# A change to a kernel

A Trainium2 kernel in Tile. Each change is traced through the code before it is run; then its result is given, and at the end why.

## The inputs

From the reference program:

~~~python
kernel_name = 'mk_adaln_d1_jaxref_r4_bd4b18'
~~~

The reference program's inputs, by name, type and shape:

~~~text
L0_attn_x: float32 [8, 1024, 256]
L0_attn_A: float32 [256, 256]
L0_attn_B: float32 [256, 256]
L0_attn_C: float32 [256, 256]
L0_attn_gamma: float32 [256]
L0_attn_beta: float32 [256]
L0_ffn_wf: float32 [256, 256]
L0_ffn_uf: float32 [256, 256]
L0_ffn_bf: float32 [256]
L0_ffn_wi: float32 [256, 256]
L0_ffn_ui: float32 [256, 256]
L0_ffn_bi: float32 [256]
L0_ffn_wc: float32 [256, 256]
L0_ffn_uc: float32 [256, 256]
L0_ffn_bc: float32 [256]
L0_ffn_wo: float32 [256, 256]
L0_ffn_uo: float32 [256, 256]
L0_ffn_bo: float32 [256]
L0_ffn_in_c: float32 [256]
L0_c: float32 [8, 256]
L0_wmod: float32 [256, 1536]
~~~

## The kernel

This version passes the check below.

~~~python
from collections import deque
from contextlib import ExitStack
import concourse.bass as bass
import concourse.tile as tile
from concourse import mybir
from concourse.masks import make_identity
from concourse._compat import with_exitstack
F32 = mybir.dt.float32
I32 = mybir.dt.int32
AF = mybir.ActivationFunctionType
ALU = mybir.AluOpType
AX = mybir.AxisListType
PSUM = bass.MemoryType.PSUM
DRAM = bass.MemoryType.DRAM
P = 128
NB = 8
S = 1024
D = 256
KC = D // P
J = 16
L = S // J
WARM = 56
UNIT = 8
GROUP = 16
NGROUP = L // GROUP
TOL = 2.0 ** -20
EPS = 1e-5
FLOOR = 0.25
@with_exitstack
def adaln_kernel(
    ctx: ExitStack,
    tc: tile.TileContext,
    x: bass.AP,
    A: bass.AP,
    B: bass.AP,
    C: bass.AP,
    gamma: bass.AP,
    beta: bass.AP,
    wf: bass.AP,
    uf: bass.AP,
    bf: bass.AP,
    wi: bass.AP,
    ui: bass.AP,
    bi: bass.AP,
    wc: bass.AP,
    uc: bass.AP,
    bc: bass.AP,
    wo: bass.AP,
    uo: bass.AP,
    bo: bass.AP,
    in_c: bass.AP,
    c: bass.AP,
    wmod: bass.AP,
    out: bass.AP,
):
    nc = tc.nc
    ctx.enter_context(tc.manual_schedule())
    const = ctx.enter_context(tc.tile_pool(name="const", bufs=1))
    big = ctx.enter_context(tc.tile_pool(name="big", bufs=1))
    ld = ctx.enter_context(tc.tile_pool(name="ld", bufs=6))
    late = ctx.enter_context(tc.tile_pool(name="late", bufs=1))
    gates_p = ctx.enter_context(tc.tile_pool(name="gates_p", bufs=5))
    cpool = ctx.enter_context(tc.tile_pool(name="cpool", bufs=2))
    small = ctx.enter_context(tc.tile_pool(name="small", bufs=3))
    dram = ctx.enter_context(tc.tile_pool(name="dram", bufs=1, space=DRAM))
    psum = ctx.enter_context(tc.tile_pool(name="psum", bufs=3, space=PSUM))
    def bank(shape, name, tag="mm", bufs=3):
        n = 1
        for v in shape[1:]:
            n *= v
        t = psum.tile([P, 512], F32, tag=tag, name=name, bufs=bufs)[: shape[0], :n]
        if len(shape) == 3:
            t = t.rearrange("p (a b) -> p a b", a=shape[1])
        return t
    def rec_bank(wide=False):
        return bank([P, KC, NB * J], "rec", *(("mm", 3) if wide else ("rec", 2)))
    def load_tile(name):
        return ld.tile([P, 2, D], F32, tag="ld", name=name)
    T = big.tile([P, KC, NB, L * J], F32, name="T")
    H = big.tile([P, KC, NB, L * J], F32, name="H")
    E = big.tile([P, KC, NB, J + 1], F32, name="E")
    def at_step(s):
        return slice(s * J, (s + 1) * J)
    ident = const.tile([P, P], F32, name="ident")
    make_identity(nc, ident)
    mhalf = const.tile([P, 4], F32, name="mhalf")
    nc.gpsimd.memset(mhalf, -0.5)
    ones = const.tile([P, 1], F32, name="ones")
    nc.gpsimd.memset(ones, 1.0)
    nc.gpsimd.memset(E, 0.0)
    wT = {n: const.tile([P, KC, D], F32, name=f"{n}T") for n in
          ("A", "B", "C", "wf", "uf", "wi", "ui", "wc", "uc", "wo", "uo")}
    bias = {n: const.tile([P, KC], F32, name=f"{n}_col") for n in ("bf", "bi", "bc", "in_c")}
    first = {n: const.tile([P, KC], F32, name=f"{n}_first") for n in ("bf", "bi", "bc")}
    bo_bc = const.tile([P, D], F32, name="bo_bc")
    mods = const.tile([P, 4, NB], F32, name="mods")
    gg = const.tile([P, NB, D], F32, name="gg")
    gbeta = const.tile([P, NB, D], F32, name="gbeta")
    gb = const.tile([P, NB, D], F32, name="gb")
    scT = const.tile([P, KC, NB], F32, name="scT")
    scR = const.tile([P, KC, P], F32, name="scR")
    rows = dram.tile([3, NB * D], F32, name="rows")
    h1_rows = dram.tile([NB, S, D], F32, name="h1_rows")
    def unit_rows(t, b, u):
        return t[b].rearrange("(j s) d -> s j d", j=J)[u * UNIT : (u + 1) * UNIT]
    def by_step(t):
        return t.rearrange("b (j s) d -> (b j) s d", j=J)
    def x_place(u):
        spots = {2: (0, 2), 3: (0, 3), 4: (1, 3)}
        if u in (0, 1):
            return [gates_p.tile([P, 2, D], F32, tag="gate", name=f"x{u}") for _ in range(4)]
        if u in spots:
            k, pair = spots[u]
            t = H[:, k, :, pair * 2 * P : (pair + 1) * 2 * P]
        else:
            t = {5: gg, 6: gbeta, 7: gb}[u]
        return [t[:, :4, :], t[:, 4:, :]]
    def load_mod(col, queue):
        w = load_tile(f"wm_{col}")
        queue.dma_start(w, wmod[:, col * D : (col + 1) * D].rearrange("(k p) j -> p k j", p=P))
        return w
    def load_weight(src, name, queue):
        w = load_tile(f"{name}_nat")
        queue.dma_start(w, src.rearrange("(o p) i -> p o i", p=P))
        return w
    def silu_c():
        pair = load_tile("c_sb")
        c_sb, sig = pair[:NB, 0, :], pair[:NB, 1, :]
        nc.scalar.dma_start(c_sb, c)
        return c_sb, sig
    def silu_t(c_sb, sig):
        nc.scalar.activation(sig, c_sb, AF.Sigmoid)
        nc.vector.tensor_tensor(sig, c_sb, sig, ALU.mult)
        ps = bank([P, KC, NB], "scT_ps")
        for k in range(KC):
            nc.tensor.transpose(ps[:, k, :], sig[:, k * P : (k + 1) * P], ident[:NB, :NB])
        nc.scalar.copy(scT, ps)
        nc.vector.tensor_copy(
            scR.rearrange("p k (b j) -> p k b j", b=NB),
            ps.unsqueeze(3).to_broadcast([P, KC, NB, J]),
        )
    def mod_rows(w, i):
        ps = bank([P, D], f"row_ps_{i}", "gate")
        for k in range(KC):
            nc.tensor.matmul(ps, scR[:, k, :], w[:, k, :], start=(k == 0), stop=(k == KC - 1))
        if i == 0:
            nc.scalar.copy(row_mod[:, 0, :], ps)
        else:
            nc.scalar.add(row_mod[:, 1, :], ps, 1.0)
    def mod_cols(w, i, j0):
        ps = bank([P, 2, NB], f"mod_ps_{i}", "gate")
        for o in range(KC):
            for k in range(KC):
                nc.tensor.matmul(
                    ps[:, o, :], w[:, k, o * P : (o + 1) * P], scT[:, k, :],
                    start=(k == 0), stop=(k == KC - 1),
                )
            yield 4
        dst = mods[:, j0 + 2 * i : j0 + 2 * i + 2, :]
        if i == 0:
            nc.scalar.copy(dst, ps)
        else:
            nc.scalar.add(dst, ps, 1.0)
    def gate_rows(wa, wb, gm):
        ps = bank([NB, 2, D], "gate_ps", "gate")
        for g, w in enumerate((wa, wb)):
            for k in range(KC):
                nc.tensor.matmul(
                    ps[:, g, :], scT[:, k, :], w[:, k, :], start=(k == 0), stop=(k == KC - 1)
                )
        sgn, mag = load_tile("sgn")[:NB, :, :], load_tile("mag")[:NB, :, :]
        nc.vector.tensor_scalar(sgn, ps, 0.0, 2.0, ALU.is_ge, ALU.mult)
        nc.vector.tensor_scalar(sgn, sgn, -1.0, None, ALU.add)
        yield
        nc.vector.tensor_tensor(mag, sgn, ps, ALU.mult)
        yield
        nc.vector.scalar_tensor_tensor(mag, mag, FLOOR, sgn, ALU.max, ALU.mult)
        yield
        for i in range(2):
            nc.vector.tensor_tensor(sgn[:, i, :], mag[:, 0, :], gm[:, i, :], ALU.mult)
        for i, src in enumerate((sgn[:, 0, :], sgn[:, 1, :], mag[:, 1, :])):
            nc.sync.dma_start(rows[i].rearrange("(b d) -> b d", b=NB), src)
    def spread(i):
        dst = (gbeta, gg, gb)[i]
        nc.sync.dma_start(dst.rearrange("p b d -> p (b d)"), rows[(1, 0, 2)[i]].partition_broadcast(P))
    def transposed(name, w, tag, copy=None):
        ps = bank([P, KC, D], f"{name}_ps", tag)
        for k in range(KC):
            for o in range(KC):
                nc.tensor.transpose(
                    ps[:, k, o * P : (o + 1) * P], w[:, o, k * P : (k + 1) * P], ident
                )
            yield 2
        (copy or nc.scalar.copy)(wT[name], ps)
    def whole(parts):
        for _ in parts:
            pass
    def first_bias():
        for n, w in (("bf", "uf"), ("bi", "ui"), ("bc", "uc")):
            ps = bank([P, KC], f"{n}_ps", "gate")
            for m in range(KC):
                for k in range(KC):
                    nc.tensor.matmul(
                        ps[:, m : m + 1], wT[w][:, k, m * P : (m + 1) * P],
                        bias["in_c"][:, k : k + 1], start=(k == 0), stop=(k == KC - 1),
                    )
            for m in range(KC):
                nc.scalar.activation(
                    first[n][:, m : m + 1], ps[:, m : m + 1], AF.Identity,
                    bias=bias[n][:, m : m + 1],
                )
            yield 8
    def stats(dst, src, tag):
        st = small.tile([P, 6], F32, tag=f"st{tag}", name=f"st{tag}")
        nc.vector.bn_stats(st, src)
        nc.vector.bn_aggr(dst, st)
    def rstd_of(mv, n, tag):
        v = small.tile([P, n], F32, tag=f"v{tag}", name=f"v{tag}")
        nc.vector.tensor_scalar(v, mv[:, :, 1], EPS, None, ALU.add)
        r = small.tile([P, n], F32, tag=f"r{tag}", name=f"r{tag}")
        nc.gpsimd.tensor_tensor(r, v, mhalf[:, :n], ALU.pow)
        return r
    class FirstNorm:
        def __init__(self, keep=False):
            self.keep, self.tiles, self.ends, self.known, self.tp = keep, [], {}, {}, {}
        def load(self, s0, t):
            n = t.shape[1]
            nc.sync.dma_start(t, by_step(x)[:, s0 : s0 + n, :])
            self.tiles += [(s0 + q, t[:, q, :]) for q in range(n)]
            if self.keep:
                self.ends[s0 + n - 1] = (s0, t)
        def load_unit(self, u):
            for i, t in enumerate(x_place(u)):
                self.load(u * UNIT + i * t.shape[1], t)
        def measure(self, i):
            if i >= len(self.tiles):
                return
            n = 2 if i < 4 else 4
            if i % n == 0:
                self.mv = small.tile([P, 4, 2], F32, tag="mv1", name="mv1")[:, :n, :]
            stats(self.mv[:, i % n, :], self.tiles[i][1], "1")
            if i % n == n - 1:
                r = rstd_of(self.mv, n, "1")
                for q in range(n):
                    self.known[i - i % n + q] = (self.mv[:, q, 0:1], r[:, q : q + 1])
        def shift(self, i):
            if i >= len(self.tiles):
                return
            row, (m, r) = self.tiles[i][1], self.known.pop(i)
            nc.vector.scalar_tensor_tensor(
                row, row, m, row_mod[:, 1, :], ALU.subtract, ALU.mult
            )
            nc.vector.scalar_tensor_tensor(row, row, r, row_mod[:, 0, :], ALU.mult, ALU.add)
            if self.tiles[i][0] in self.ends:
                s0, t = self.ends[self.tiles[i][0]]
                nc.sync.dma_start(by_step(h1_rows)[:, s0 : s0 + t.shape[1], :], t)
        def turn(self, i):
            if i >= len(self.tiles):
                return
            tp = self.tp[i] = bank([P, KC, P], "tp1", "gate")
            for k in range(KC):
                nc.tensor.transpose(
                    tp[:, k, :], self.tiles[i][1][:, k * P : (k + 1) * P], ident
                )
        def place(self, i):
            if i in self.tp:
                nc.scalar.copy(T[:, :, :, at_step(self.tiles[i][0])], split(self.tp.pop(i)))
    def seed_b(s, wide=False):
        ps = rec_bank(wide)
        for k in range(KC):
            for m in range(KC):
                nc.tensor.matmul(
                    ps[:, m, :], wT["B"][:, k, m * P : (m + 1) * P], T[:, k, :, at_step(s)],
                    start=(k == 0 and m == 0), stop=False, skip_group_check=True,
                )
        return ps
    def seed_h(s):
        ps = rec_bank()
        nc.scalar.copy(split(ps), H[:, :, :, at_step(s)])
        return ps
    def split(ps):
        return ps.rearrange("p k (b j) -> p k b j", b=NB)
    def keep_b(ps, s):
        nc.scalar.copy(H[:, :, :, at_step(s)], split(ps))
    def add_a(ps, src):
        for k in range(KC):
            for m in range(KC):
                nc.tensor.matmul(
                    ps[:, m, :], wT["A"][:, k, m * P : (m + 1) * P], src[:, k, :, :],
                    start=False, stop=(k == KC - 1), skip_group_check=True,
                )
    starts, ends = E[:, :, :, 0:J], E[:, :, :, 1 : J + 1]
    class Sweep:
        def __init__(self, keep, direct=0):
            self.keep, self.direct, self.src, self.ps = keep, direct, starts, {}
        def seed(self, s):
            if s < L and s not in self.ps:
                self.ps[s] = seed_b(s) if s < self.direct else seed_h(s)
        def step(self, s):
            ps = self.ps.pop(s)
            add_a(ps, self.src)
            self.seed(s + 1)
            if self.keep:
                dst = H[:, :, :, at_step(s)]
            elif s == L - 1:
                dst = ends
            else:
                dst = split(load_tile("h")[:, :, : NB * J])
            nc.scalar.activation(dst, split(ps), AF.Tanh)
            self.src = dst
    class Behind:
        def __init__(self):
            self.xt, self.py, self.r3, self.po, self.pre, self.o = {}, {}, {}, {}, {}, {}
            self.ct, self.ut, self.h1 = {}, {}, {}
        def at(self, i):
            g, b = divmod(i, NB)
            return g, b, slice(g * 2 * P, (g + 1) * 2 * P)
        def load(self, i):
            g, b, _ = self.at(i)
            for name, to, src in (("xt", self.xt, x), ("h1", self.h1, h1_rows)):
                t = to[i] = load_tile(name)
                for q in range(2):
                    nc.sync.dma_start(t[:, q, :], unit_rows(src, b, 2 * g + q))
        def add_beta(self, i):
            g, b, _ = self.at(i)
            nc.gpsimd.tensor_tensor(
                self.xt[i], self.xt[i],
                gbeta[:, b, :].unsqueeze(1).to_broadcast([P, 2, D]), ALU.add,
            )
        def project(self, i, quads=(0, 1)):
            g, b, _ = self.at(i)
            if 0 in quads:
                self.py[i] = bank([P, 2, D], "py")
            py = self.py[i]
            for q in quads:
                cq = slice((2 * g + q) * P, (2 * g + q + 1) * P)
                for k in range(KC):
                    nc.tensor.matmul(
                        py[:, q, :], H[:, k, b, cq], wT["C"][:, k, :],
                        start=(k == 0), stop=(k == KC - 1),
                    )
        def norms(self, i, between=None):
            g, b, cols = self.at(i)
            py, xt, h1 = self.py.pop(i), self.xt.pop(i), self.h1.pop(i)
            nc.vector.tensor_tensor(py, py, h1, ALU.add)
            mv = small.tile([P, 2, 2], F32, tag="mv2", name="mv2")
            for q in range(2):
                stats(mv[:, q, :], py[:, q, :], "2")
            r = rstd_of(mv, 2, "2")
            for q in range(2):
                nc.vector.scalar_tensor_tensor(
                    T[:, q, b, cols], py[:, q, :], mv[:, q, 0:1], gg[:, b, :],
                    ALU.subtract, ALU.mult,
                )
            mv3 = small.tile([P, 2, 2], F32, tag="mv3", name="mv3")
            for q in range(2):
                nc.vector.scalar_tensor_tensor(
                    H[:, q, b, cols], T[:, q, b, cols], r[:, q : q + 1], xt[:, q, :],
                    ALU.mult, ALU.add,
                )
                stats(mv3[:, q, :], H[:, q, b, cols], "3")
            r3 = rstd_of(mv3, 2, "3")
            if between is not None:
                between()
            nmr = small.tile([P, 2], F32, tag="nmr", name="nmr")
            for q in range(2):
                nc.vector.tensor_scalar(
                    nmr[:, q : q + 1], mv3[:, q, 0:1], r3[:, q : q + 1], -1.0, ALU.mult, ALU.mult
                )
            self.r3[i] = (nmr, r3)
        def second_rows(self, i):
            g, b, cols = self.at(i)
            nmr, r3 = self.r3.pop(i)
            for q in range(2):
                nc.scalar.activation(
                    T[:, q, b, cols], H[:, q, b, cols], AF.Identity,
                    bias=nmr[:, q : q + 1], scale=r3[:, q : q + 1],
                )
        def second(self, i):
            g, b, cols = self.at(i)
            tp = bank([P, KC, 2 * P], "tp2")
            for q in range(2):
                for k in range(KC):
                    nc.tensor.transpose(
                        tp[:, k, q * P : (q + 1) * P],
                        T[:, q, b, g * 2 * P + k * P : g * 2 * P + (k + 1) * P], ident,
                    )
            for k in range(KC):
                nc.scalar.activation(
                    T[:, k, b, cols], tp[:, k, :], AF.Identity,
                    bias=mods[:, k, b : b + 1], scale=mods[:, 2 + k, b : b + 1],
                )
        names = (("i", "wi", "ui", "bi", AF.Sigmoid), ("g", "wc", "uc", "bc", AF.Tanh),
                 ("f", "wf", "uf", "bf", AF.Sigmoid))
        def gates_x(self, i):
            g, b, cols = self.at(i)
            for n, w, u, bs, func in self.names:
                pre = self.pre[i, n] = bank([P, KC, 2 * P], f"p{n}", "gate")
                for m in range(KC):
                    for k in range(KC):
                        nc.tensor.matmul(
                            pre[:, m, :], wT[w][:, k, m * P : (m + 1) * P], T[:, k, b, cols],
                            start=(m == 0 and k == 0), stop=(b == 0 and k == KC - 1),
                            skip_group_check=True,
                        )
        def gates_c(self, i):
            g, b, cols = self.at(i)
            if b == 0:
                self.ct[g] = cpool.tile([P, KC, 2 * P], F32, tag="c", name="ct")
            ct, act = self.ct[g], {}
            for n, w, u, bs, func in self.names:
                pre = self.pre.pop((i, n))
                if b > 0:
                    for m in range(KC):
                        for k in range(KC):
                            nc.tensor.matmul(
                                pre[:, m, :], wT[u][:, k, m * P : (m + 1) * P], ct[:, k, :],
                                start=False, stop=True, skip_group_check=True,
                            )
                act[n] = gates_p.tile([P, KC, 2 * P], F32, tag="gate", name=f"g{n}")
                col = (first if b == 0 else bias)[bs]
                for m in range(KC):
                    nc.scalar.activation(
                        act[n][:, m, :], pre[:, m, :], func, bias=col[:, m : m + 1]
                    )
            nc.gpsimd.tensor_tensor(act["i"], act["i"], act["g"], ALU.mult)
            if b == 0:
                for m in range(KC):
                    nc.vector.scalar_tensor_tensor(
                        ct[:, m, :], act["f"][:, m, :], bias["in_c"][:, m : m + 1],
                        act["i"][:, m, :], ALU.mult, ALU.add,
                    )
            else:
                nc.vector.tensor_tensor(act["f"], act["f"], ct, ALU.mult)
                nc.vector.tensor_tensor(ct, act["f"], act["i"], ALU.add)
        def last_c(self, g):
            ct = self.ct.pop(g)
            pu = bank([P, 2, D], "pu")
            for q in range(2):
                for k in range(KC):
                    nc.tensor.matmul(
                        pu[:, q, :], ct[:, k, q * P : (q + 1) * P], wT["uo"][:, k, :],
                        start=(k == 0), stop=(k == KC - 1),
                    )
            ut = self.ut[g] = late.tile([P, 2, D], F32, tag="ut", name="ut")
            nc.vector.tensor_tensor(ut, pu, bo_bc.unsqueeze(1).to_broadcast([P, 2, D]), ALU.add)
        def out_mm(self, i, tag="mm", split=False):
            g, b, cols = self.at(i)
            po = None
            for q in range(2):
                cq = slice((2 * g + q) * P, (2 * g + q + 1) * P)
                if po is None or split:
                    po = bank([P, 2, D], "po", tag if q == 0 else "mm")
                self.po[i, q] = po
                for k in range(KC):
                    nc.tensor.matmul(
                        po[:, q, :], T[:, k, b, cq], wT["wo"][:, k, :],
                        start=(k == 0), stop=(k == KC - 1),
                    )
        def out_add(self, i):
            g, b, cols = self.at(i)
            po = [self.po.pop((i, q)) for q in range(2)]
            o = self.o[i] = load_tile("o")
            for q in range(2) if po[0] is not po[1] else [slice(0, 2)]:
                src = po[0] if po[0] is po[1] else po[q]
                nc.vector.tensor_tensor(o[:, q], src[:, q], self.ut[g][:, q], ALU.add)
                nc.scalar.activation(o[:, q], o[:, q], AF.Tanh)
        def out_tail(self, i):
            g, b, cols = self.at(i)
            o = self.o.pop(i)
            last = i == NGROUP * NB - 1
            for q in range(2) if last else [slice(0, 2)]:
                row = gb[:, b, :]
                if not last:
                    row = row.unsqueeze(1).to_broadcast([P, 2, D])
                nc.vector.tensor_tensor(o[:, q], o[:, q], row, ALU.mult)
                add = nc.vector if last else nc.gpsimd
                add.tensor_tensor(H[:, q, b, cols], H[:, q, b, cols], o[:, q], ALU.add)
                for h in (q,) if last else range(2):
                    queue = nc.scalar if last and h else nc.sync
                    queue.dma_start(unit_rows(out, b, 2 * g + h), H[:, h, b, cols])
        def run(self, sweep=None, make=None, compare=None):
            n = NGROUP * NB
            lag = 3
            steps = deque(range(GROUP, L)) if sweep is not None else ()
            checks = []
            def step():
                if steps:
                    s = steps.popleft()
                    sweep.step(s)
                    if s == L - 1:
                        checks.append(compare())
            def have(i):
                return 0 <= i < n
            if sweep is None:
                self.load(0)
                self.add_beta(0)
            for t in range(n + lag + NB + 2):
                j, o = t - lag, t - lag - NB
                for check in checks:
                    next(check, None)
                if have(t + 1):
                    self.load(t + 1)
                if have(j):
                    self.gates_c(j)
                early = sweep is not None and t < lag
                if not early:
                    if have(t):
                        self.project(t)
                    step()
                else:
                    step()
                    self.project(t, (0,))
                    step()
                    self.project(t, (1,))
                    self.norms(t)
                    step()
                    if have(t - 1):
                        self.second_rows(t - 1)
                        make(4)
                        self.second(t - 1)
                    make(8 if t < lag - 1 else 99)
                    step()
                if have(j + 1):
                    self.gates_x(j + 1)
                wait = j >= 0 and j % NB == 0
                if have(t - 1) and not early:
                    self.second_rows(t - 1)
                    if not wait:
                        self.second(t - 1)
                last = t == n + lag - 1
                if have(o):
                    if t < n + lag:
                        self.out_mm(o)
                    if wait and have(t - 1):
                        self.second(t - 1)
                    self.out_add(o)
                elif wait and have(t - 1):
                    self.second(t - 1)
                if last:
                    self.out_mm(o + 1, "gate")
                if have(j) and j % NB == NB - 1:
                    self.last_c(j // NB)
                if have(o + 1) and t >= n + lag - 1:
                    if not last:
                        self.out_mm(o + 1, "gate" if t % 2 else "mm", split=o + 2 == n)
                if have(o - 1):
                    self.out_tail(o - 1)
                if have(t) and not early:
                    self.norms(t)
                if have(t + 1):
                    self.add_beta(t + 1)
                if not early:
                    step()
    c_sb, sig = silu_c()
    norm = FirstNorm(True)
    wm = [load_mod(0, nc.scalar), load_mod(1, nc.scalar)]
    x1 = x_place(1)
    norm.load(UNIT, x1[0])
    nat = {n: load_weight(w, n, nc.sync) for n, w in (("B", B), ("A", A))}
    for q in range(1, 4):
        norm.load(UNIT + 2 * q, x1[q])
    for u in range(2, UNIT):
        norm.load_unit(u)
    silu_t(c_sb, sig)
    row_mod = late.tile([P, 2, D], F32, tag="ut", name="row_mod")
    norm.measure(0)
    norm.measure(1)
    for i in range(2):
        mod_rows(wm[i], i)
    whole(transposed("B", nat["B"], "mm", nc.vector.tensor_copy))
    for i in range(2):
        norm.shift(i)
        norm.turn(i)
        norm.place(i)
    norm.measure(2)
    norm.measure(3)
    whole(transposed("A", nat["A"], "mm"))
    def gate_tables():
        wa, wb = load_mod(2, nc.sync), load_mod(5, nc.sync)
        gm = load_tile("gm")[:NB, :, :]
        nc.sync.dma_start(gm[:, 0, :], gamma.partition_broadcast(NB))
        nc.sync.dma_start(gm[:, 1, :], beta.partition_broadcast(NB))
        nc.sync.dma_start(bo_bc, bo.partition_broadcast(P))
        for n, v in (("bf", bf), ("bi", bi), ("bc", bc), ("in_c", in_c)):
            nc.sync.dma_start(bias[n], v.rearrange("(k p) -> p k", p=P))
        yield
        yield
        for _ in gate_rows(wa, wb, gm):
            yield
    def weights():
        todo = [("C", C), ("wi", wi), ("wc", wc), ("wf", wf), (3, None), (4, None),
                ("ui", ui), ("uc", uc), ("uf", uf), (None, None), ("wo", wo), ("uo", uo)]
        ahead, done = deque(), 0
        def fetch():
            while todo and len(ahead) < 4:
                n, w = todo.pop(0)
                if n is None:
                    ahead.append((n, None))
                elif w is None:
                    ahead.append((n, load_mod(n, nc.sync)))
                else:
                    ahead.append((n, load_weight(w, n, nc.sync)))
        fetch()
        yield 0
        while ahead:
            n, w = ahead.popleft()
            done += 1
            if n is None:
                parts = first_bias()
            elif n in (3, 4):
                parts = mod_cols(w, n - 3, 0)
            else:
                parts = transposed(
                    n, w, "gate", nc.vector.tensor_copy if done < 9 else nc.scalar.copy
                )
            yield from parts
            fetch()
    def make(records):
        while records > 0:
            n = next(made, None)
            if n is None:
                return
            records -= n
    tables, made = gate_tables(), weights()
    def ahead(i):
        norm.shift(i + 4)
        norm.measure(i + 8)
    ps = {}
    for i in range(2):
        s = L - WARM + i
        ps[s] = seed_b(s, True)
        keep_b(ps[s], s)
        norm.shift(i + 2)
        norm.turn(i + 2)
        norm.measure(i + 4)
    norm.measure(6)
    norm.measure(7)
    sweep = Sweep(True, direct=L - WARM)
    src = None
    for s in range(L - WARM, L):
        m = s - (L - WARM)
        cur = ps.pop(s)
        if src is not None:
            add_a(cur, src)
        if m == 2 * UNIT:
            norm.load_unit(0)
        src = ends if s == L - 1 else H[:, :, :, at_step(s % (L - WARM))]
        nc.scalar.activation(src, split(cur), AF.Tanh)
        norm.place(m + 2)
        norm.place(m + 3)
        ahead(m)
        if s + 2 < L:
            ps[s + 2] = seed_b(s + 2, True)
            keep_b(ps[s + 2], s + 2)
        else:
            sweep.seed(s + 2 - L)
        norm.turn(m + 4)
        if s >= 33 and s % 3 == 0:
            next(tables, None)
    for _ in tables:
        pass
    behind = Behind()
    for s in range(GROUP):
        sweep.step(s)
        norm.place(WARM + 2 + s)
        norm.place(WARM + 3 + s)
        ahead(WARM + s)
        norm.turn(WARM + 4 + s)
        if s == UNIT:
            for i in range(3):
                spread(i)
        if s == 0:
            next(made)
        if s >= GROUP // 2:
            make(6)
        if s == 10:
            behind.load(0)
            behind.add_beta(0)
    flag = const.tile([1, 1], I32, name="flag")
    def compare():
        diff, near = load_tile("diff"), load_tile("near")
        diff, near = (
            t.rearrange("p k d -> p (k d)")[:, : KC * NB * J].rearrange("p (a j) -> p a j", j=J)
            for t in (diff, near)
        )
        nc.vector.tensor_tensor(
            diff, H[:, :, :, at_step(L - 1)].rearrange("p k b j -> p (k b) j"),
            E[:, :, :, 1:].rearrange("p k b j -> p (k b) j"), ALU.subtract,
        )
        nc.vector.tensor_scalar(near, diff, TOL, None, ALU.is_le)
        nc.vector.scalar_tensor_tensor(near, diff, -TOL, near, ALU.is_ge, ALU.mult)
        count = small.tile([P, 1], F32, tag="count", name="count")
        nc.vector.tensor_reduce(count, near, AX.XY, ALU.add)
        yield
        total = bank([1, 1], "total")
        nc.tensor.matmul(total, count, ones, start=True, stop=True)
        nc.vector.tensor_scalar(flag, total, float(P * KC * NB * J), None, ALU.not_equal)
    behind.run(sweep, make, compare)
    again = nc.values_load(flag[0:1, 0:1], min_val=0, max_val=1)
    with tc.If(again != 0):
        row_mod = late.tile([P, 2, D], F32, tag="ut", name="row_mod")
        for i in range(2):
            mod_rows(load_mod(i, nc.sync), i)
        for u in range(L // UNIT):
            redo = FirstNorm()
            for q in range(0, UNIT, 2):
                redo.load(u * UNIT + q, load_tile("xs"))
            for i in range(UNIT):
                redo.measure(i)
            for i in range(UNIT):
                redo.shift(i)
                redo.turn(i)
                redo.place(i)
            for s in range(u * UNIT, (u + 1) * UNIT):
                keep_b(seed_b(s), s)
        for keep in (False, True):
            with tc.For_i(0, 1 if keep else J - 1, 1):
                again_sweep = Sweep(keep)
                again_sweep.seed(0)
                for s in range(L):
                    again_sweep.step(s)
        Behind().run()
_INS = ['L0_attn_x', 'L0_attn_A', 'L0_attn_B', 'L0_attn_C', 'L0_attn_gamma', 'L0_attn_beta',
        'L0_ffn_wf', 'L0_ffn_uf', 'L0_ffn_bf', 'L0_ffn_wi', 'L0_ffn_ui', 'L0_ffn_bi',
        'L0_ffn_wc', 'L0_ffn_uc', 'L0_ffn_bc', 'L0_ffn_wo', 'L0_ffn_uo', 'L0_ffn_bo',
        'L0_ffn_in_c', 'L0_c', 'L0_wmod']
_OUTS = [((NB, S, D), 'float32')]
def kernel(**inputs):
    import numpy as _np
    import concourse.bacc as _bacc
    import concourse.tile as _tile
    from concourse import mybir as _mybir
    from concourse.bass_utils import run_bass_kernel_spmd as _run
    nc = _bacc.Bacc("TRN2", target_bir_lowering=False, num_devices=1)
    arrays, args = {}, []
    for name in _INS:
        a = _np.ascontiguousarray(inputs[name])
        arrays[f"in_{name}_dram"] = a
        args.append(nc.dram_tensor(f"in_{name}_dram", a.shape, _mybir.dt.from_np(a.dtype), kind="ExternalInput").ap())
    for i, (shape, dtype) in enumerate(_OUTS):
        dt = _mybir.dt.from_np(_np.dtype(dtype))
        args.append(nc.dram_tensor(f"out_{i}_dram", shape, dt, kind="ExternalOutput").ap())
    with _tile.TileContext(nc) as tc:
        adaln_kernel(tc, *args)
    r = _run(nc, [arrays], core_ids=[0])
    got = tuple(r.results[0][f"out_{i}_dram"] for i in range(len(_OUTS)))
    return got[0]
~~~

## The check

Each version is built for the chip and then run in the instruction-level simulator with its race detector on. The run must end, and the outputs must be finite and agree with the reference within bounds. A version can fail by a data race, a semaphore race, a deadlock, NaN or inf, wrong values, a read of memory that it has not written, or a refusal by the build. The simulator fills memory that was never written with NaN and refuses most reads of bytes that still belong to an earlier tile. Tile gives a tile its slot at its first write; tiles of one tag take their slots in the order in which the code first writes them, while other ready work may be reordered; a deadlock over slots is found when the kernel is built.

## Change 1, to the kernel above

~~~diff
--- before.py
+++ after.py
@@ -217,7 +217,7 @@
     def rstd_of(mv, n, tag):
         v = small.tile([P, n], F32, tag=f"v{tag}", name=f"v{tag}")
         nc.vector.tensor_scalar(v, mv[:, :, 1], EPS, None, ALU.add)
-        r = small.tile([P, n], F32, tag=f"r{tag}", name=f"r{tag}")
+        r = small.tile([P, n], F32, tag=f"r{tag}", name=f"r{tag}", bufs=6)
         nc.gpsimd.tensor_tensor(r, v, mhalf[:, :n], ALU.pow)
         return r
     class FirstNorm:
@@ -315,10 +315,13 @@
         def at(self, i):
             g, b = divmod(i, NB)
             return g, b, slice(g * 2 * P, (g + 1) * 2 * P)
-        def load(self, i):
+        def load(self, i, pool=None):
             g, b, _ = self.at(i)
             for name, to, src in (("xt", self.xt, x), ("h1", self.h1, h1_rows)):
-                t = to[i] = load_tile(name)
+                if pool is None:
+                    t = to[i] = load_tile(name)
+                else:
+                    t = to[i] = pool.tile([P, 2, D], F32, tag="gate", name=name)
                 for q in range(2):
                     nc.sync.dma_start(t[:, q, :], unit_rows(src, b, 2 * g + q))
         def add_beta(self, i):
@@ -327,54 +330,51 @@
                 self.xt[i], self.xt[i],
                 gbeta[:, b, :].unsqueeze(1).to_broadcast([P, 2, D]), ALU.add,
             )
-        def project(self, i, quads=(0, 1)):
+        def project(self, i, halves=(0, 1)):
             g, b, _ = self.at(i)
-            if 0 in quads:
-                self.py[i] = bank([P, 2, D], "py")
-            py = self.py[i]
-            for q in quads:
+            py = bank([P, len(halves), D], "py")
+            self.py[i, halves] = py
+            for n, q in enumerate(halves):
                 cq = slice((2 * g + q) * P, (2 * g + q + 1) * P)
                 for k in range(KC):
                     nc.tensor.matmul(
-                        py[:, q, :], H[:, k, b, cq], wT["C"][:, k, :],
+                        py[:, n, :], H[:, k, b, cq], wT["C"][:, k, :],
                         start=(k == 0), stop=(k == KC - 1),
                     )
-        def norms(self, i, between=None):
+        def norms(self, i, halves=(0, 1)):
             g, b, cols = self.at(i)
-            py, xt, h1 = self.py.pop(i), self.xt.pop(i), self.h1.pop(i)
-            nc.vector.tensor_tensor(py, py, h1, ALU.add)
-            mv = small.tile([P, 2, 2], F32, tag="mv2", name="mv2")
-            for q in range(2):
-                stats(mv[:, q, :], py[:, q, :], "2")
-            r = rstd_of(mv, 2, "2")
-            for q in range(2):
+            py, xt, h1 = self.py.pop((i, halves)), self.xt[i], self.h1[i]
+            n = len(halves)
+            nc.vector.tensor_tensor(py, py, h1[:, halves[0] : halves[0] + n, :], ALU.add)
+            mv = small.tile([P, 2, 2], F32, tag="mv2", name="mv2")[:, :n, :]
+            for m in range(n):
+                stats(mv[:, m, :], py[:, m, :], "2")
+            r = rstd_of(mv, n, "2")
+            for m, q in enumerate(halves):
                 nc.vector.scalar_tensor_tensor(
-                    T[:, q, b, cols], py[:, q, :], mv[:, q, 0:1], gg[:, b, :],
+                    T[:, q, b, cols], py[:, m, :], mv[:, m, 0:1], gg[:, b, :],
                     ALU.subtract, ALU.mult,
                 )
-            mv3 = small.tile([P, 2, 2], F32, tag="mv3", name="mv3")
-            for q in range(2):
+            mv3 = small.tile([P, 2, 2], F32, tag="mv3", name="mv3")[:, :n, :]
+            for m, q in enumerate(halves):
                 nc.vector.scalar_tensor_tensor(
-                    H[:, q, b, cols], T[:, q, b, cols], r[:, q : q + 1], xt[:, q, :],
+                    H[:, q, b, cols], T[:, q, b, cols], r[:, m : m + 1], xt[:, q, :],
                     ALU.mult, ALU.add,
                 )
-                stats(mv3[:, q, :], H[:, q, b, cols], "3")
-            r3 = rstd_of(mv3, 2, "3")
-            if between is not None:
-                between()
-            nmr = small.tile([P, 2], F32, tag="nmr", name="nmr")
-            for q in range(2):
+                stats(mv3[:, m, :], H[:, q, b, cols], "3")
+            r3 = rstd_of(mv3, n, "3")
+            nmr = small.tile([P, 2], F32, tag="nmr", name="nmr", bufs=6)[:, :n]
+            for m, q in enumerate(halves):
                 nc.vector.tensor_scalar(
-                    nmr[:, q : q + 1], mv3[:, q, 0:1], r3[:, q : q + 1], -1.0, ALU.mult, ALU.mult
-                )
-            self.r3[i] = (nmr, r3)
+                    nmr[:, m : m + 1], mv3[:, m, 0:1], r3[:, m : m + 1], -1.0, ALU.mult, ALU.mult
+                )
+                self.r3[i, q] = (nmr[:, m : m + 1], r3[:, m : m + 1])
         def second_rows(self, i):
             g, b, cols = self.at(i)
-            nmr, r3 = self.r3.pop(i)
             for q in range(2):
+                nmr, r3 = self.r3.pop((i, q))
                 nc.scalar.activation(
-                    T[:, q, b, cols], H[:, q, b, cols], AF.Identity,
-                    bias=nmr[:, q : q + 1], scale=r3[:, q : q + 1],
+                    T[:, q, b, cols], H[:, q, b, cols], AF.Identity, bias=nmr, scale=r3
                 )
         def second(self, i):
             g, b, cols = self.at(i)
@@ -510,17 +510,19 @@
                     step()
                 else:
                     step()
-                    self.project(t, (0,))
+                    self.project(t, (1,))
+                    self.norms(t, (1,))
                     step()
-                    self.project(t, (1,))
-                    self.norms(t)
+                    make(6)
                     step()
                     if have(t - 1):
                         self.second_rows(t - 1)
-                        make(4)
+                        make(2)
                         self.second(t - 1)
-                    make(8 if t < lag - 1 else 99)
+                    else:
+                        make(6)
                     step()
+                    make(6 if t < lag - 1 else 99)
                 if have(j + 1):
                     self.gates_x(j + 1)
                 wait = j >= 0 and j % NB == 0
@@ -612,7 +614,7 @@
                 parts = mod_cols(w, n - 3, 0)
             else:
                 parts = transposed(
-                    n, w, "gate", nc.vector.tensor_copy if done < 9 else nc.scalar.copy
+                    n, w, "gate", nc.scalar.copy if done < 4 else nc.vector.tensor_copy
                 )
             yield from parts
             fetch()
@@ -672,11 +674,20 @@
                 spread(i)
         if s == 0:
             next(made)
-        if s >= GROUP // 2:
-            make(6)
-        if s == 10:
-            behind.load(0)
+        if s == 5:
+            behind.load(0, gates_p)
+            behind.load(1, gates_p)
             behind.add_beta(0)
+            behind.add_beta(1)
+        if s >= UNIT:
+            if s in (8, 10, 12):
+                behind.project(s // 2 - 4, (0,))
+                behind.norms(s // 2 - 4, (0,))
+            else:
+                make(6)
+        if s == 9:
+            behind.load(2)
+            behind.add_beta(2)
     flag = const.tile([1, 1], I32, name="flag")
     def compare():
         diff, near = load_tile("diff"), load_tile("near")
~~~

### Trace

1. The diff, in its order.
 - `rstd_of`: `r` tags get `bufs=6` in `small`.
 - `Behind.load`: optional `pool`, so `xt`/`h1` may use tag "gate" of `gates_p`.
 - `project`: `halves` replaces `quads`; one "mm" bank per call, key `(i, halves)`.
 - `norms`: works per half on `py`, `mv`, `mv3`, `nmr` (`bufs=6`); still writes `T[:, q, b, cols]` and `H[:, q, b, cols]`; `r3` keyed `(i, q)`.
 - `second_rows`: pops `(i, q)`.
 - `run`, early trips: only half 1 is projected and normed; the `make` calls are redistributed.
 - `weights`: the copy engine choice changes.
 - GROUP loop: loads 0 and 1 with their `add_beta` at s=5; `project`/`norms` of half 0 at s=8, 10, 12; `make(6)` on the other s >= 8; load 2 at s=9.

2. Statistic tiles. `small` tiles `r` hold at most 4 floats, so six of each cost little. For early records, half 0 produces `r3[(0,0)]`, `(1,0)`, `(2,0)` and later half 1 produces `(i,1)`. `second_rows(t - 1)` needs both. Up to five "r3"/"nmr" tiles are alive (three from half 0, then two from half 1 of records 0 and 1), below 6. This closes.

3. Could the "gate" tag of `gates_p` run out? It has 5 slots. The four x0 tiles are indices 56..63 of `norm.tiles`. `ahead(WARM + s)` shifts index 60+s, so index 63 is shifted at s=3, and `norm.turn(WARM + 4 + s)` turns 63 at s=3. That is their last access. At s=5 four tiles are written (xt0, h1_0, xt1, h1_1). The record-1 pair ends at s=10 and the record-0 pair at t=0. `gates_c(0)` asks for slots at t=3. Closed.

4. Does the s=5 load read `h1_rows` before it is stored? Record 0 needs units 0 and 1. Unit 1 is stored in the first trips of the warm loop, and the last pair of unit 0 is stored when index 63 is shifted at s=3. All stores precede the load in the code, and the DRAM tile dependency orders them. Closed.

5. The "ld" tag has 6 slots. `fetch` keeps at most 4 (3 ahead plus the one in work). Load 2 at s=9 adds two, giving 6, and these end at s=12. At t=0 `self.load(t + 1)` still runs and loads record 1 again, then `self.add_beta(t + 1)` adds beta to the fresh tile. `self.xt[1]` is simply replaced, so beta is added once per tile. The count is again 4+2. Closed for space.

6. Who writes `gbeta` before `behind.add_beta(0)` at s=5? The unchanged lines are `if s == UNIT: for i in range(3): spread(i)`, with `UNIT = 8`. `spread(0)` writes `gbeta` at s=8. Before that, `x_place(6)` uses `gbeta` as the landing place of unit 6 (steps 48..55, indices 40..47), shifted by m=43. So at s=5 the tile holds the modulated rows of unit 6. The bytes are written and finite, under the same tile name, so nothing refuses the read. xt0 and xt1 receive x plus unrelated rows, and xt0 is used for both halves of record 0. This is a wrong-value fault. In the old code `add_beta(0)` stood at s=10, behind the spread.

7. What does `behind.project(0, (0,))` read at s=8? It reads `H[:, k, 0, 0:128]` (steps 0..7) and `wT["C"][:, k, :]`. Steps 0..7 have been swept by s=7, so H is written. `gg` is spread earlier in trip s=8, before `norms`, so that read is also ordered.

8. Who writes `wT["C"]`? Only `transposed("C", ...)` inside `weights()`, through `(copy or nc.scalar.copy)(wT[name], ps)`. The generator runs by hand as follows. `next(made)` at s=0 executes `fetch()` and stops at `yield 0`: four natural weights are loaded and no transpose has been issued. `make` is not called in the warm loop. For s=1..7 the condition `s >= UNIT` is false. At s=8 the branch `s in (8, 10, 12)` is taken, so `make` is not called there either. The first `make(6)` is at s=9. It resumes through C's first `yield 2` (k=0) and second (k=1), and on the third `next` issues the C copy and goes on to wi.

9. Could other code have filled `wT["C"]` earlier? `whole(transposed("B", ...))` and the A call write only `wT["B"]` and `wT["A"]`. `make_identity` and the memsets touch `ident`, `mhalf`, `ones` and `E`. The tile has its own name in `const` and no memset. Hence at s=8 all four matmul operands taken from `wT["C"]` (two k's, one half, 256 columns each) are from a tile whose first write comes later in the code. The read stands before the write on every schedule: `manual_schedule` keeps code order only within each engine, but a dependency tracker sees this as a read followed by a write, so it never moves the write ahead.

10. The former code called `make(6)` at s=8, 9, ..., 15 and projected first at t=0 of `run`, so C was complete long before. The changed trip at s=8 is the only moment C is missing: at s=10, `project(1, (0,))` comes after the C copy of s=9.

11. The destination of the early `norms` remains. It writes `H[:, q, b, cols]` with q=0 and `cols` = 0:256, which is plane 0 over steps 0..15 of batch 0, not the first 128 columns. At s=8 steps 9..15 have not been swept; `seed_h(s)` copies their B term from `H[:, :, :, at_step(s)]`. By the end of sweep step 8, `self.seed(9)` has been read, but seeds 10..15 of plane 0, batch 0 are overwritten with output rows. `project(0, (1,))` later also reads `H[:, 0, 0, 128:256]`, likewise clobbered or derived from clobbered seeds. Tile orders these accesses, so no race arises; the numbers are wrong. The same occurs for batches 1 and 2 at s=10 and s=12.

12. Operand legality: `py` views are PSUM on VectorE with one PSUM input, the additions of beta on GpSimd touch only SBUF, and the bank of one half is 256 fp32. The Trainium skill's PSUM page states GpSimd cannot touch PSUM, and no new line does so. The changed copies in `weights` read PSUM on ScalarE or VectorE, both allowed.

13. Weighing. Three faults are certain on every schedule: `add_beta` with a stale `gbeta` at s=5, the read of unwritten `wT["C"]` at s=8, and the overwritten H seeds from s=8 on. The first and third give only finite wrong results that show at the final comparison. The second is met during the run, or already when the tile is placed, since it has no slot before its first write. The forecast is therefore a read of memory that was never written, at `project(0, (0,))` in trip s=8.

Verdict before the run: it reads memory that it has not written, or goes out of bounds (chance of passing: 2 in 100).

### Result

The version read memory that it had not written, or went out of bounds.

~~~text
RuntimeError: Attempt to read data for sbuf tensor CT_98 (id: 14) accessed memory that's uninitialized
~~~

## Trying a fix

Step 8 found it: `CT_98` is `wT["C"]`, named by `f"{n}T"`; `project(0, (0,))` at s=8 precedes the first `make(6)`. The repair must supply C first, and also mend step 6's early `add_beta` and step 11's overwritten `H`.

~~~diff
--- before.py
+++ after.py
@@ -357,10 +357,11 @@
                 )
             mv3 = small.tile([P, 2, 2], F32, tag="mv3", name="mv3")[:, :n, :]
+            dst = T if halves == (0,) else H
             for m, q in enumerate(halves):
                 nc.vector.scalar_tensor_tensor(
-                    H[:, q, b, cols], T[:, q, b, cols], r[:, m : m + 1], xt[:, q, :],
+                    dst[:, q, b, cols], T[:, q, b, cols], r[:, m : m + 1], xt[:, q, :],
                     ALU.mult, ALU.add,
                 )
-                stats(mv3[:, m, :], H[:, q, b, cols], "3")
+                stats(mv3[:, m, :], dst[:, q, b, cols], "3")
             r3 = rstd_of(mv3, n, "3")
             nmr = small.tile([P, 2], F32, tag="nmr", name="nmr", bufs=6)[:, :n]
@@ -513,4 +514,5 @@
                     self.project(t, (1,))
                     self.norms(t, (1,))
+                    nc.vector.tensor_copy(H[:, 0, t, : 2 * P], T[:, 0, t, : 2 * P])
                     step()
                     make(6)
@@ -670,5 +672,5 @@
         ahead(WARM + s)
         norm.turn(WARM + 4 + s)
-        if s == UNIT:
+        if s == 4:
             for i in range(3):
                 spread(i)
@@ -681,5 +683,5 @@
             behind.add_beta(1)
         if s >= UNIT:
-            if s in (8, 10, 12):
+            if s in (9, 11, 13):
                 behind.project(s // 2 - 4, (0,))
                 behind.norms(s // 2 - 4, (0,))
~~~

`make(6)` at s=8 now issues the C copy before the projection at s=9, and `s // 2 - 4` still gives 0, 1, 2. The spread at s=4 precedes both `add_beta` calls. Half 0 rests in `T`, whose steps 0..15 have no reader left, and reaches `H` after half 1 is projected. The risk is slot order: "ld" peaks at six live tiles, and each new one finds an earlier tile finished. A pass is likely. Chance of passing: 87 in 100.

The patched version passed the check.

The run confirms the set of hunks on the simulator; the patched version was not run on a chip. The patch cures the fault: C is copied before its first read. It gives up one trip of lead: the half-0 projections stand at s=9, 11 and 13. By the code, a `make(4)` at s=7, with the copy ahead of the last `yield 2`, would also put C's copy before its first read. No run tested the hunks for steps 6 and 11 alone.

## Why change 1 failed

The deciding rule, that a matmul operand must be written before it is read, comes from the check; the order comes from the code. Before the change the first projection stood in `run`, after eight `make(6)` calls, so the weights it takes were in place. A chip would be harmed too, since the code would multiply by whatever SBUF held (not run).

The trace in hindsight. The forecast was right. Steps 7 and 8 decided it. Step 9 is false in "all four matmul operands": one half times `KC` = 2 gives two matmuls. Step 4 is false in "Unit 1 is stored in the first trips of the warm loop": shifts 0 to 3 come before the loop, so two of its four pairs are stored earlier. Step 5 is false in "The count is again 4+2": five `make(6)` calls precede t=0, so `ui` is in work with `uc`, `uf` and the tile-less `None` entry ahead, and the count is 3+2, which still fits. Step 13's "already when the tile is placed" was a guess; the message is a read error in the run.

The second faults, steps 6 and 11, stand in the code, but no run shows them. The patched version has neither: the spread moves to s=4, and the half-0 row stays in `T` and is copied to `H` only after `project(t, (1,))`.

To carry over. When a consumer is moved earlier past a generator that issues its producer in portions, count the `next` calls before the first use and check whether the final copy stands before or after the last `yield`.
